# A change to a kernel

A Trainium2 kernel in raw Bass for eight cores. Each change is traced through the code before it is run; then its result is given, and at the end why.

## The inputs

From the reference program:

~~~python
kernel_name = 'mk_xattn_seq_d4_seqx_r4_b9c2e9'
~~~

The reference program's inputs, by name, type and shape, before any split over the cores:

~~~text
x: float32 [8, 256, 256]
ctx_768: float32 [8, 77, 192]
mask_BxS2_if1: int32 [8, 77]
L0_xattn_ln1_g: float32 [256]
L0_xattn_ln1_b: float32 [256]
L0_xattn_ln2_g: float32 [256]
L0_xattn_ln2_b: float32 [256]
L0_xattn_ln3_g: float32 [256]
L0_xattn_ln3_b: float32 [256]
L0_xattn_sa_wq: float32 [256, 1024]
L0_xattn_sa_wk: float32 [256, 1024]
L0_xattn_sa_wv: float32 [256, 1024]
L0_xattn_sa_wo: float32 [1024, 256]
L0_xattn_sa_bo: float32 [256]
L0_xattn_ca_wq: float32 [256, 1024]
L0_xattn_ca_wk: float32 [192, 1024]
L0_xattn_ca_wv: float32 [192, 1024]
L0_xattn_ca_wo: float32 [1024, 256]
L0_xattn_ca_bo: float32 [256]
L0_xattn_ff_w1: float32 [256, 2048]
L0_xattn_ff_b1: float32 [2048]
L0_xattn_ff_w2: float32 [1024, 256]
L0_xattn_ff_b2: float32 [256]
L1_xattn_wq1: float32 [1024, 256]
L1_xattn_wk1: float32 [1024, 256]
L1_xattn_wv1: float32 [1024, 256]
L1_xattn_wo1: float32 [256, 1024]
L1_xattn_bo1: float32 [256]
L1_xattn_wq2: float32 [1024, 256]
L1_xattn_wk2: float32 [1024, 192]
L1_xattn_wv2: float32 [1024, 192]
L1_xattn_wo2: float32 [256, 1024]
L1_xattn_bo2: float32 [256]
L1_xattn_w_geglu: float32 [2048, 256]
L1_xattn_b_geglu: float32 [2048]
L1_xattn_w_ffout: float32 [256, 1024]
L1_xattn_b_ffout: float32 [256]
L1_xattn_ln1_g: float32 [256]
L1_xattn_ln1_b: float32 [256]
L1_xattn_ln2_g: float32 [256]
L1_xattn_ln2_b: float32 [256]
L1_xattn_ln3_g: float32 [256]
L1_xattn_ln3_b: float32 [256]
L2_xattn_Wq: float32 [256, 2048]
L2_xattn_Wk: float32 [192, 2048]
L2_xattn_Wv: float32 [192, 2048]
L2_xattn_Wo: float32 [2048, 256]
L2_xattn_gamma: float32 [256]
L2_xattn_beta: float32 [256]
L3_xattn_ln1_g: float32 [256]
L3_xattn_ln1_b: float32 [256]
L3_xattn_ln2_g: float32 [256]
L3_xattn_ln2_b: float32 [256]
L3_xattn_ln3_g: float32 [256]
L3_xattn_ln3_b: float32 [256]
L3_xattn_Wq1: float32 [256, 1024]
L3_xattn_Wk1: float32 [256, 1024]
L3_xattn_Wv1: float32 [256, 1024]
L3_xattn_Wo1: float32 [1024, 256]
L3_xattn_bo1: float32 [256]
L3_xattn_Wq2: float32 [256, 1024]
L3_xattn_Wk2: float32 [192, 1024]
L3_xattn_Wv2: float32 [192, 1024]
L3_xattn_Wo2: float32 [1024, 256]
L3_xattn_bo2: float32 [256]
L3_xattn_Wff1: float32 [256, 2048]
L3_xattn_bff1: float32 [2048]
L3_xattn_Wff2: float32 [1024, 256]
L3_xattn_bff2: float32 [256]
~~~

## The kernel

This version passes the check below. Parts that the changes do not touch are left out, as marked.

~~~python
import numpy as np
import concourse.bass as bass
from concourse import mybir
F32 = mybir.dt.float32
F32R = mybir.dt.float32r
I32 = mybir.dt.int32
ALU = mybir.AluOpType
ACT = mybir.ActivationFunctionType
AX = mybir.AxisListType
P = 128
NCORES = 8
SEQ, DM = 256, 256
NKEY, DCTX = 77, 192
KEYP = NKEY + 1
HEADS, DH = 16, 64
DATT = HEADS * DH
SCALE = DH ** -0.5
PAIRS = HEADS // 2
DFF = 4 * DM
FFT = DFF // P
MHEADS, MDH = 8, 256
MPAIRS = MHEADS // 2
MSCALE = MDH ** -0.5
JT = SEQ // P
KT = DM // P
CROWS, CT = 96, DCTX // 96
CHUNK = 1024
NSLOT = 12
NSTAGE = 5
NWHOLE = 6
EPS = 1e-5
MASKED = 2.0 ** 127
BLOCKS = 3
PHASES = [("self", 0), ("cross", 0), ("ff", 0), ("self", 1), ("cross", 1), ("ff", 1), ("masked", 0),
          ("self", 2), ("cross", 2), ("ff", 2)]
MASKED_PHASE = 6
EARLY_CONTEXT = MASKED_PHASE + 2
FOLD_AFTER = {1: 0, 2: 1, 4: 2, 5: 3}
FOLD_NAMES = ("MK", "MQ", "MV", "MO")
CHUNKS_OF = {
# ... lines 41 to 45 left out
CONTEXT = ["K0", "V0", "K1", "V1"]
SPLIT_NAMES = [(_g, _n) for _g, (_kind, _) in enumerate(PHASES) for _n in CHUNKS_OF[_kind]]
WHOLE_NAMES = []
# ... lines 49 to 53 left out
WHOLE_AFTER = {7: 6, 20: 1, 22: 2, 23: 1, 25: 1, 26: 3, 31: 4, 39: 3, 40: 1, 44: 3, 48: 3}
STREAM = []
# ... lines 56 to 59 left out
INDEX = {key: i for i, key in enumerate(STREAM)}
NCHUNKS = len(STREAM)
WHOLE = [INDEX[key] for key in WHOLE_NAMES]
SPLIT = [INDEX[key] for key in SPLIT_NAMES]
NTH = {i: n for part in (WHOLE, SPLIT) for n, i in enumerate(part)}
BY_VECTOR = SPLIT[0:3]
BY_POOL = SPLIT[3:]
SPLIT_BY = [18, 22, 27, 36, 40, 45, 48, 54, 54, 54]
def rows_of(i):
    g, name = STREAM[i]
    return CROWS if name[:2] in ("MK", "MV") or (PHASES[g][0] == "cross" and name[0] in "KV") else P
def build(nc, x_in, w_in, ctx_in, mask_in, ln_in, ffb_in, bias_in, mln_in, out):
    def sem(name):
        return nc.alloc_semaphore(name)
    def sb(name, shape, dtype=F32):
        return nc.alloc_sbuf_tensor(name, shape, dtype)
    def ps(name):
        return nc.alloc_psum_tensor(name, [P, 512], F32)
    X = sb("X", [P, JT, DM])
    W = sb("W", [P, NSLOT, 2, CHUNK], F32R)
# ... lines 80 to 98 left out
    V = sb("V", [P, JT, HEADS, DH])
    mv_ = V[0:KEYP, :, :, :].rearrange("p j i d -> p (j i d)")
    Vc = sb("Vc", [NKEY, HEADS, DH])
# ... lines 102 to 105 left out
    oTh, oTl = sb("oTh", [P, 2, SEQ], F32R), sb("oTl", [P, 2, SEQ], F32R)
# ... lines 107 to 114 left out
    bankQ, bankO, bankM, bankA = ps("Q"), ps("O_ps"), ps("M"), ps("A")
# ... lines 116 to 143 left out
    S = {}
# ... lines 145 to 152 left out
        S[kind] = {n: sem(f"{kind}_{n}") for n in names.split()}
    went_on = {nc.gpsimd.engine: sem("pool_went_on"), nc.vector.engine: sem("dve_went_on")}
    def after(eng, semaphore, count):
        if count > 0:
            eng.wait_ge(semaphore, count)
    def hold(eng, semaphore, count):
        eng.wait_ge(semaphore, count)
        eng.sem_inc(went_on[eng.engine], 1)
    def norms(g):
        return sum(PHASES[i][0] != "masked" for i in range(g + 1))
# ... lines 163 to 175 left out
    def split_of(i):
        return (vector_split, 2 * BY_VECTOR.index(i) + 2) if i in BY_VECTOR else (pool_split, BY_POOL.index(i) + 1)
    def high(i):
        return W[0:rows_of(i), NTH[i] % NSLOT, 0, :]
    def low(i):
        return W[0:rows_of(i), NTH[i] % NSLOT, 1, :]
    def staged(i):
        return stage[0:rows_of(i), NTH[i] % NSTAGE, :]
    def stage_arrival(i):
        return stage_loaded[NTH[i] % NSTAGE], 16 * (NTH[i] // NSTAGE + 1)
    def whole(i):
        return W32[0:rows_of(i), NTH[i] % NWHOLE, :]
    def arrive(pe, g, name):
        i = INDEX[g, name]
        if i in WHOLE:
            pe.wait_ge(whole_loaded[NTH[i] % NWHOLE], 16 * (NTH[i] // NWHOLE + 1))
        else:
            pe.wait_ge(*split_of(i))
    def w_tile(g, name, lo, n):
        i = INDEX[g, name]
        return high(i)[:, lo:lo + n], low(i)[:, lo:lo + n]
    def whole_tile(g, name, lo, n):
        return whole(INDEX[g, name])[:, lo:lo + n]
    def product(o, lhs, rhs, start, stop, **kw):
        nc.tensor.matmul(o, lhs[0], rhs[0], start=start, stop=False, **kw)
        nc.tensor.matmul(o, lhs[0], rhs[1], start=False, stop=False, **kw)
        return nc.tensor.matmul(o, lhs[1], rhs[0], start=False, stop=stop, **kw)
    def product_early(pe, terms, late, high_there, low_there, starts=(0,), between=lambda: None):
        low_passes = []
        for n, (o, lhs, rhs, _) in enumerate(terms):
            if n < len(high_there):
                pe.wait_ge(*high_there[n])
            nc.tensor.matmul(o, lhs[0], rhs[0], start=(n in starts), stop=False, skip_group_check=True)
            nc.tensor.matmul(o, *((lhs[1], rhs[0]) if late else (lhs[0], rhs[1])), start=False, stop=False,
                             skip_group_check=True)
        between()
        for n, (o, lhs, rhs, last) in enumerate(terms):
            if n < len(low_there):
                pe.wait_ge(*low_there[n])
            low_passes.append(nc.tensor.matmul(o, *((lhs[0], rhs[1]) if late else (lhs[1], rhs[0])), start=False,
                                               stop=last, skip_group_check=True))
        return low_passes
    hT = [(hTh[:, k, :], hTl[:, k, :]) for k in range(KT)]
    def hT_there(g):
        return [[(semaphore, KT * (norms(g) - 1) + k + 1) for k in range(KT)] for semaphore in (hTh_ready, hT_ready)]
    def hT_tokens(j):
        return [(hTh[:, k, j * P:(j + 1) * P], hTl[:, k, j * P:(j + 1) * P]) for k in range(KT)]
    def turnbank(g):
        return bankM, bankT[1]
    def wholebank(g):
        bank = bankQ if PHASES[g][0] == "ff" else bankT[0]
        return bank[:, :].rearrange("p (k t) -> p k t", k=KT)
    def pe_turn_x(pe, g):
        masked = PHASES[g][0] == "masked"
        source = X if masked else xhat
        for j in range(JT):
            if masked:
                pe.wait_ge(x_done, JT * (g - 1) + j + 1)
            else:
                pe.wait_ge(xhat_ready, JT * (norms(g) - 1) + j + 1)
            for k in range(KT):
                t = nc.tensor.transpose(turnbank(g)[k][:, j * P:(j + 1) * P], source[:, j, k * P:(k + 1) * P],
                                        ident[:, :])
                if j == JT - 1:
                    t.then_inc(xT_ready, 1)
    def weigh_pair(pe, s, p, bank, heads, keys, values, there):
        for k, v in enumerate(values):
            for hh in range(2):
                if k == 0 and hh < len(there):
                    pe.wait_ge(*there[hh])
                m = nc.tensor.matmul(bank[hh * DH:(hh + 1) * DH, 0:SEQ], v[:, 2 * p + hh, :],
                                     probT[0:keys, heads[hh][0], heads[hh][1] + k * SEQ:heads[hh][1] + (k + 1) * SEQ],
                                     start=(k == 0), stop=(k == len(values) - 1), skip_group_check=True)
        m.then_inc(s["o_ready"], 1)
    def o_project(pe, s, g, r, p):
        if p % 4 == 0:
            arrive(pe, g, f"O{p // 4}")
        if p == 0:
            after(pe, x_done, JT * g)
        rhs = w_tile(g, f"O{p // 4}", (p % 4) * DM, DM)
        terms = [(accum[:, j, :], [o[:, p % 2, j * P:(j + 1) * P] for o in (oTh, oTl)], rhs, p == PAIRS - 1)
                 for j in range(JT)]
        product_early(pe, terms, 0, [(s["o_high"], PAIRS * r + p + 1)], [(s["o_split"], PAIRS * r + p + 1)],
                      starts=(0,) if p == 0 else ())[-1].then_inc(s["o_step"], 1)
    def pe_self(pe, g):
        s, r = S["self"], PHASES[g][1]
        def qk(p):
            if p % 2 == 0:
                arrive(pe, g, f"QK{p // 2}")
            if p > 0:
                pe.wait_ge(s["qk_copied"], PAIRS * r + p)
            if p == 0:
                after(pe, fold_done, folded_before(g) - 1)
                if g + 1 == EARLY_CONTEXT:
                    pe.wait_ge(S["cross"]["k_copied"], 2 * r + 1)
            terms = [(bankQ[:, half * SEQ:(half + 1) * SEQ],
                      w_tile(g, f"QK{p // 2}", half * 512 + k * 256 + (p % 2) * P, P), hT[k], k == KT - 1)
                     for k in range(KT) for half in range(2)]
            there = [[signal for signal in part for half in range(2)] for part in hT_there(g)] if p == 0 else ((), ())
            product_early(pe, terms, 1, *there)[-1].then_inc(s["qk_ready"], 1)
        def values(n):
            half, j = n // 2, n % 2
            if j == 0:
                arrive(pe, g, f"V{half}")
            if n == 2 and g + 1 == EARLY_CONTEXT:
                pe.wait_ge(S["cross"]["k_copied"], 2 * r + 2)
            if n == 3:
                after(pe, fold_done, folded_before(g))
            for k in range(KT):
                m = product(valuebank[n][:, :], hT_tokens(j)[k], w_tile(g, f"V{half}", k * 512, 512),
                            start=(k == 0), stop=(k == KT - 1))
            m.then_inc(s["v_ready"], 1)
        def scores(p):
            pe.wait_ge(s["qk_copied"], PAIRS * r + p + 1)
            if p == 0:
                after(pe, fold_done, folded_before(g))
                if g + 1 == EARLY_CONTEXT:
                    pe.wait_ge(S["cross"]["v_copied"], 2 * r + 2)
            else:
                pe.wait_ge(s["p_norm"], HEADS * r + 2 * p - 1)
            u = p % 2
            halves_ = [slice(0, DH), slice(DH, 2 * DH)]
            for j in range(JT):
                for hh, i in enumerate(halves_):
                    m = nc.tensor.matmul(headbank[(2 * p + hh) % 3][:, j * SEQ:(j + 1) * SEQ], qkT[i, u, j * P:(j + 1) * P],
                                         qkT[i, u, SEQ:2 * SEQ], start=True, stop=True)
            m.then_inc(s["s_ready"], 1)
        def turn(h):
            pe.wait_ge(s["p_norm"], HEADS * r + h + 1)
            if h < 2:
                pe.wait_ge(s[("v_by_act", "v_by_dve")[h]], 2 * r + 1)
            else:
                pe.wait_ge(s[("pT_by_act", "pT_by_dve")[h % 2]], PAIRS * r + h // 2)
            for k in range(JT):
                for j in range(JT):
                    t = nc.tensor.transpose(bankT[h % 2][:, k * SEQ + j * P:k * SEQ + (j + 1) * P],
                                            prob[:, h % 2, j * SEQ + k * P:j * SEQ + (k + 1) * P],
                                            ident[:, :])
            t.then_inc(s["pT_ready"], 1)
        def weigh(p):
            after(pe, s["o_split"], PAIRS * r + p)
            if p == 0:
                pe.wait_ge(s["v_by_act"], 2 * r + 2)
                pe.wait_ge(s["v_by_dve"], 2 * r + 2)
            there = [(s[n], PAIRS * r + p + 1) for n in ("pT_by_act", "pT_by_dve")]
            weigh_pair(pe, s, p, bankO, [(0, 0), (1, 0)], P, [V[:, j, :, :] for j in range(JT)], there)
# ... lines 322 to 347 left out
    def cross_keys(pe, g, half):
        s, r = S["cross"], PHASES[g][1]
        arrive(pe, g, f"K{half}")
        if r == 0 and half == 0:
            pe.wait_ge(ctx_loaded, 16)
            pe.wait_ge(ctx_padded, 1)
        for i in range(4):
            for c in range(CT):
                m = nc.tensor.matmul(keybank[half][:, i * KEYP:(i + 1) * KEYP],
                                     whole_tile(g, f"K{half}", c * 512 + i * P, P), ctx[:, c, :],
                                     start=(c == 0), stop=(c == CT - 1))
        m.then_inc(s["k_ready"], 1)
    def cross_valuebank(g, half):
        return bankS[1] if half == 0 else bankS[0] if g == EARLY_CONTEXT else bankA
    def cross_values(pe, g, half):
        s, r = S["cross"], PHASES[g][1]
        arrive(pe, g, f"V{half}")
        for c in range(CT):
            m = nc.tensor.matmul(cross_valuebank(g, half)[0:NKEY, :], ctx[:, c, 0:NKEY],
                                 whole_tile(g, f"V{half}", c * 512, 512), start=(c == 0), stop=(c == CT - 1))
        m.then_inc(s["v_ready"], 1)
    def pe_cross(pe, g):
        s, r = S["cross"], PHASES[g][1]
        def query(p):
            if p % 4 == 0:
                arrive(pe, g, f"Q{p // 4}")
            after(pe, s["q_copied"], PAIRS * r + p - 1)
            terms = [(query_bank(p), w_tile(g, f"Q{p // 4}", k * 512 + (p % 4) * P, P), hT[k], k == KT - 1)
                     for k in range(KT)]
            low = product_early(pe, terms, 1, *(hT_there(g) if p == 0 else ((), ())))
            low[-1].then_inc(s["q_ready"], 1)
        def scores(p):
            if p in (0, PAIRS // 2):
                pe.wait_ge(s["k_copied"], 2 * r + 1 + p // (PAIRS // 2))
            if p >= 2:
                pe.wait_ge(s["p_norm"], PAIRS * r + p - 1)
            if p == 1:
                pe.wait_ge(s["v_copied"], 2 * r + 1)
            u = p % 2
            pe.wait_ge(s["q_copied"], PAIRS * r + p + 1)
            for j in range(JT):
                m = nc.tensor.matmul(bankS[u][:, j * 2 * KEYP:(j + 1) * 2 * KEYP], qkT[:, u, j * P:(j + 1) * P],
                                     kT[:, p, :, :].rearrange("p e c -> p (e c)"), start=True, stop=True)
            m.then_inc(s["s_ready"], 1)
        def turn(p):
            pe.wait_ge(s["p_norm"], PAIRS * r + p + 1)
            if p >= 2:
                pe.wait_ge(s["pT_copied"], PAIRS * r + p - 1)
            turn_quad(p % 2, bankT[p % 2]).then_inc(s["pT_ready"], 1)
        def weigh(p):
            after(pe, s["o_split"], PAIRS * r + p)
            if p == 0:
                pe.wait_ge(s["v_copied"], 2 * r + 2)
                pe.wait_ge(s["k_copied"], 2 * r + 2)
            weigh_pair(pe, s, p, bankO, [(p % 2, 0), (p % 2, SEQ)], NKEY, [Vc[:, :, :]], [(s["pT_copied"], PAIRS * r + p + 1)])
        query(0)
        query(1)
        scores(0)
        query(2)
        scores(1)
        if g != EARLY_CONTEXT:
            pe.wait_ge(x_done, JT * g)
            cross_values(pe, g, 1)
        for p in range(PAIRS):
            turn(p)
            if p + 3 < PAIRS:
                query(p + 3)
            if p == PAIRS - 4:
                scores(PAIRS - 2)
            if 2 <= p != PAIRS - 2:
                o_project(pe, s, g, r, p - 2)
            if p >= 1:
                weigh(p - 1)
            if p == PAIRS - 2:
                o_project(pe, s, g, r, p - 2)
            if p + 2 < PAIRS - 2:
                scores(p + 2)
            elif p == PAIRS - 4:
                scores(PAIRS - 1)
            if p == PAIRS - 3 and g in FOLD_AFTER:
                fold_unit(pe, g, 0)
        weigh(PAIRS - 1)
        o_project(pe, s, g, r, PAIRS - 2)
        o_project(pe, s, g, r, PAIRS - 1)
        pe_fold(pe, g)
    def query_bank(p):
        return qkbank[p % 2][:, 0:SEQ]
    def turn_quad(u, bank):
        for j in range(JT):
            for hh in range(2):
                i, o = 2 * j + hh, quad_of(j, hh)
                t = nc.tensor.transpose(bank[0:NKEY, o * P:(o + 1) * P], prob[:, u, i * NKEY:(i + 1) * NKEY], ident[:, :])
        return t
    def folded_before(g):
        return MPAIRS * sum(i < g for i in FOLD_AFTER)
    def fold_bank(g, u):
        return foldbank["last" if g + 1 == MASKED_PHASE else PHASES[g][0]][u]
    def fold_unit(pe, g, u):
        stage_ = FOLD_AFTER[g]
        name = f"{FOLD_NAMES[stage_]}{u}"
        arrive(pe, g, name)
        bank = fold_bank(g, u)
        if bank is bankA:
            pe.wait_ge(x_done, JT * (g + 1))
        if stage_ > 0 and stage_ != 2:
            pe.wait_ge(fold_done, MPAIRS * (stage_ - 1) + u + 1)
        if stage_ in (0, 2):
            for i in range(4):
                for c in range(CT):
                    m = nc.tensor.matmul(bank[:, i * KEYP:(i + 1) * KEYP], whole_tile(g, name, c * 512 + i * P, P),
                                         ctx[:, c, :], start=(c == 0), stop=(c == CT - 1))
        elif stage_ == 1:
            for k in range(KT):
                for hh in range(2):
                    i = 2 * k + hh
                    for d in range(2):
                        m = nc.tensor.matmul(bank[:, i * KEYP:(i + 1) * KEYP],
                                             whole_tile(g, name, (2 * hh + d) * DM + k * P, P),
                                             foldT[:, 4 * u + 2 * hh + d, :], start=(d == 0), stop=(d == 1))
        else:
            for hh in range(2):
                for d in range(2):
                    m = nc.tensor.matmul(bank[0:KEYP, hh * DM:(hh + 1) * DM], foldT[:, 4 * u + 2 * hh + d, :],
                                         whole_tile(g, name, (2 * hh + d) * DM, DM), start=(d == 0), stop=(d == 1))
        m.then_inc(fold_ready, 1)
    def pe_fold(pe, g):
        if g in FOLD_AFTER:
            for u in range(1, MPAIRS):
                fold_unit(pe, g, u)
        if g + 1 < len(PHASES):
            pe_turn_x(pe, g + 1)
    def pe_ff(pe, g):
# ... lines 480 to 494 left out
        def down(i):
            if i % 4 == 0:
                arrive(pe, g, f"D{i // 4}")
            if i == 0:
                after(pe, x_done, JT * g)
            rhs = w_tile(g, f"D{i // 4}", (i % 4) * DM, DM)
            terms = [(accum[:, j, :], [f[:, i % 2, j * P:(j + 1) * P] for f in (qkh, qkl)], rhs, i == FFT - 1)
                     for j in range(JT)]
            product_early(pe, terms, 0, [(s["f_high"], FFT * r + i + 1)], [(s["f_split"], FFT * r + i + 1)],
                          starts=(0,) if i == 0 else ())[-1].then_inc(s["f_step"], 1)
        up(0)
        up(1)
# ... lines 507 to 514 left out
    def pe_masked(pe, g):
        s = S["masked"]
        def scores(u):
            if u == 0:
                pe.wait_ge(fold_done, MPAIRS * 2)
                pe.wait_ge(mask_ready, 3)
            if u >= 2:
                pe.wait_ge(fold_done, MPAIRS * 3 + 2)
            for j in range(JT):
                o = scorebank[u][:, j * 2 * KEYP:(j + 1) * 2 * KEYP]
                for k in range(KT):
                    if u == 0 and j == 0:
                        pe.wait_ge((xT_by_act, xT_by_dve)[k], 1)
                    nc.tensor.matmul(o, xT[:, k, j * P:(j + 1) * P],
                                     mkT[:, 4 * u + 2 * k:4 * u + 2 * k + 2, :].rearrange("p i c -> p (i c)"),
                                     start=(j == 0 and k == 0), stop=False, skip_group_check=True)
                m = nc.tensor.matmul(o, ones[:, :], maskrow[:, :, :].rearrange("p e c -> p (e c)"), start=False, stop=True,
                                     skip_group_check=True)
            m.then_inc(s["s_ready"], 1)
        def turn(u):
            pe.wait_ge(s["p_norm"], u + 1)
            if u == 1:
                pe.wait_ge(xT_by_dve, 1)
            after(pe, s["pT_copied"], u - 1)
            turn_quad(u % 2, maskedbank[u % 2]).then_inc(s["pT_ready"], 1)
        def weigh(u):
            if u == 0:
                pe.wait_ge(fold_done, MPAIRS * 4)
            pe.wait_ge(s["pT_copied"], u + 1)
            for j in range(JT):
                for hh in range(2):
                    i = quad_of(j, hh)
                    m = nc.tensor.matmul(accum[:, j, :], probT[0:NKEY, u % 2, i * P:(i + 1) * P],
                                         mv_[0:NKEY, (2 * u + hh) * MDH:(2 * u + hh + 1) * MDH],
                                         start=(u == 0 and j == 0 and hh == 0), stop=(u == MPAIRS - 1 and hh == 1),
                                         skip_group_check=True)
            m.then_inc(s["o_step"], 1)
        scores(0)
        scores(1)
        scores(2)
        for u in range(MPAIRS):
            turn(u)
            if u + 3 < MPAIRS:
                scores(u + 3)
            if u >= 1:
                weigh(u - 1)
        weigh(MPAIRS - 1)
        cross_keys(pe, EARLY_CONTEXT, 0)
        cross_values(pe, EARLY_CONTEXT, 0)
        cross_values(pe, EARLY_CONTEXT, 1)
        cross_keys(pe, EARLY_CONTEXT, 1)
        pe_turn_x(pe, g + 1)
    def copy(o, i):
        return nc.scalar.activation(o, i, ACT.Copy)
    def act_split(act, i, halves_=range(2)):
        for half in halves_:
            if half == 0:
                act.wait_ge(*stage_arrival(i))
            part = slice(half * CHUNK // 2, (half + 1) * CHUNK // 2)
            copy(high(i)[:, part], staged(i)[:, part]).then_inc(vector_high, 1)
    def act_hT_high(act, g):
        for k in range(KT):
            act.wait_ge(xT_ready, KT * g + k + 1)
            source = turnbank(g)[k][:, 0:SEQ]
            if k > 0:
                act.wait_ge(hT32_ready, KT * (norms(g) - 1) + 1)
            gain, offset = gain_of(g, k)
            i = nc.scalar.activation(hTh[:, k, :], source, ACT.Identity, scale=gain, bias=offset)
            i.then_inc(hTh_ready, 1)
    def act_x_copy(act, g):
        act.wait_ge(xT_ready, KT * g + 1)
        copy(xT[:, 0, :], turnbank(g)[0][:, 0:SEQ]).then_inc(xT_by_act, 1)
    def act_o_high(act, s, r, p, bank=bankO):
        act.wait_ge(s["o_ready"], PAIRS * r + p + 1)
        after(act, s["o_step"], PAIRS * r + p - 1)
        copy(oTh[:, p % 2, :], bank[:, 0:SEQ]).then_inc(s["o_high"], 1)
    def act_bias(act, g):
        n = norms(g) + 1
        if PHASES[g][0] != "masked" and n < norms(len(PHASES) - 1):
            after(act, xb_done, n - 1)
            act.dma_start(bias[:, n % 2, :], bias_in[n:n + 1, :].partition_broadcast(P)).then_inc(bias_loaded[n % 2], 16)
    def act_k_copy(act, r, half):
        s = S["cross"]
        if half == 0:
            act.wait_ge(keys_zeroed, 1)
        act.wait_ge(s["k_ready"], 2 * r + half + 1)
        for e in range(2):
            i = copy(*key_columns(half, e))
        i.then_inc(s["k_copied"], 1)
    def act_cross_v(act, g, half):
        s, r = S["cross"], PHASES[g][1]
        act.wait_ge(s["v_ready"], 2 * r + half + 1)
        copy(Vc[:, 8 * half:8 * half + 8, :], bank_pairs(cross_valuebank(g, half), NKEY)).then_inc(s["v_copied"], 1)
    def act_self(act, g):
        s, r = S["self"], PHASES[g][1]
        c = S["cross"]
        def qk_copy(p):
            act.wait_ge(s["qk_ready"], PAIRS * r + p + 1)
            after(act, s["s_ready"], PAIRS * r + p - 1)
            nc.scalar.activation(qkT[:, p % 2, 0:SEQ], bankQ[:, 0:SEQ], ACT.Copy, scale=SCALE)
            copy(qkT[:, p % 2, SEQ:512], bankQ[:, SEQ:512]).then_inc(s["qk_copied"], 1)
        def v_copy(n):
            half, j = n // 2, n % 2
            act.wait_ge(s["v_ready"], 4 * r + n + 1)
            copy(value_columns(P, j, half), bank_pairs(valuebank[n], P)).then_inc(s["v_by_act"], 1)
        def exps(h):
            act.wait_ge(s["max_ready"], HEADS * r + h + 1)
            u, hh = h // 2 % 2, h % 2
            bank = headbank[h % 3]
            for j in range(JT):
                e = nc.scalar.activation(bank[:, j * SEQ:(j + 1) * SEQ],
                                         bank[:, j * SEQ:(j + 1) * SEQ], ACT.Exp,
                                         bias=negmax[:, hh, j:j + 1], accum_out=sums[:, u, 2 * hh + j:2 * hh + j + 1])
            e.then_inc(s["exp_done"], 1)
        def pT_copy(h):
            act.wait_ge(s["pT_ready"], HEADS * r + h + 1)
            after(act, s["o_ready"], PAIRS * r + h // 2)
            copy(probT[:, h % 2, :], bankT[h % 2][:, :]).then_inc(s["pT_by_act"], 1)
        qk_copy(0)
        if g == 0:
# ... lines 635 to 637 left out
        qk_copy(1)
        exps(1)
        v_copy(2)
        for p in range(PAIRS):
            pT_copy(2 * p)
            if p + 1 < PAIRS:
                exps(2 * p + 2)
            if p + 2 < PAIRS:
                qk_copy(p + 2)
            if p + 1 < PAIRS:
                exps(2 * p + 3)
            if p + 2 == PAIRS and g + 1 != EARLY_CONTEXT:
                act_k_copy(act, r, 0)
            act_o_high(act, s, r, p)
        if g + 1 != EARLY_CONTEXT:
            act_cross_v(act, g + 1, 0)
        act_hT_high(act, g + 1)
        if g + 1 != EARLY_CONTEXT:
            act_k_copy(act, r, 1)
        act_bias(act, g)
    def value_columns(keys, j, half):
        return V[0:keys, j, 8 * half:8 * half + 8, :]
    def bank_pairs(bank, keys):
        return bank[0:keys, :].rearrange("p (i d) -> p i d", i=8)
    def key_columns(half, e):
        rows_ = slice(e * DH, (e + 1) * DH)
        return (kT[rows_, half * 4:(half + 1) * 4, e, :],
                keybank[half][rows_, 0:4 * KEYP].rearrange("p (i c) -> p i c", i=4))
    def act_cross(act, g):
        s, r = S["cross"], PHASES[g][1]
        def q_copy(p):
            act.wait_ge(s["q_ready"], PAIRS * r + p + 1)
            after(act, s["s_ready"], PAIRS * r + p - 1)
            nc.scalar.activation(qkT[:, p % 2, 0:SEQ], query_bank(p), ACT.Copy, scale=SCALE)\
                .then_inc(s["q_copied"], 1)
        def exps(p):
            act.wait_ge(s["max_ready"], PAIRS * r + p + 1)
            for j in range(JT):
                e = exp_tiles(p % 2, bankS[p % 2], j)
            e.then_inc(s["exp_done"], 1)
        q_copy(0)
        q_copy(1)
        exps(0)
        q_copy(2)
        exps(1)
        for p in range(PAIRS):
            if p == PAIRS - 3:
                exps(p + 1)
            if p == 0:
                if g != EARLY_CONTEXT:
                    act_cross_v(act, g, 1)
            elif p < PAIRS - 3:
                exps(p + 1)
            if p + 3 < PAIRS:
                q_copy(p + 3)
            if p >= 1:
                act_o_high(act, s, r, p - 1)
            if p == PAIRS - 3:
                exps(p + 2)
        act_fold(act, g, lambda: act_o_high(act, s, r, PAIRS - 1), ACT.Gelu)
        act_bias(act, g)
    def exp_tiles(u, bank, j):
        for hh in range(2):
            i = 2 * j + hh
            scores = bank[:, i * KEYP:i * KEYP + NKEY]
            e = nc.scalar.activation(scores, scores, ACT.Exp, bias=negmax[:, u, i:i + 1], accum_out=sums[:, u, i:i + 1])
        return e
    def quad_of(j, hh):
        return 2 * hh + j
    def act_fold(act, g, before_last=lambda: None, table=None):
        def load_table():
            if table is not None:
                nc.scalar.activation(warm[:, 1:2], warm[:, 0:1], table)
        def fold_copy(u):
            stage_ = FOLD_AFTER[g]
            act.wait_ge(fold_ready, MPAIRS * stage_ + u + 1)
            source = fold_bank(g, u)
            if stage_ == 3:
                i = copy(mv_[:, 512 * u:512 * (u + 1)], source[0:KEYP, :])
            else:
                i = nc.scalar.activation((mkT if stage_ == 1 else foldT)[:, 4 * u:4 * u + 4, :],
                                         source[:, 0:4 * KEYP].rearrange("p (i c) -> p i c", i=4), ACT.Copy,
                                         scale=MSCALE if stage_ == 1 else 1.0)
            i.then_inc(fold_done, 1)
        folds = g in FOLD_AFTER
        if folds:
            fold_copy(0)
        before_last()
        load_table()
        if folds:
            fold_copy(1)
            fold_copy(2)
        if g + 1 == MASKED_PHASE:
            act_x_copy(act, g + 1)
        elif g + 1 < len(PHASES):
            act_hT_high(act, g + 1)
        if folds:
            fold_copy(3)
    def act_ff(act, g):
        s, r = S["ff"], PHASES[g][1]
        if r == 0:
            act.wait_ge(consts_loaded, 32)
        def gelu(i):
            act.wait_ge(s["g_ready"], FFT * r + i + 1)
            after(act, s["f_ready"], FFT * r + i - 1)
            nc.scalar.activation(prob[:, i % 2, 0:SEQ], gatebank[i % 3][:, 0:SEQ], ACT.Gelu,
                                 bias=ffb[:, r, FFT + i:FFT + i + 1]).then_inc(s["gelu_done"], 1)
        def f_high(i):
            act.wait_ge(s["f_ready"], FFT * r + i + 1)
            after(act, s["f_step"], FFT * r + i - 1)
            copy(qkh[:, i % 2, 0:SEQ], upbank[i % 3][:, 0:SEQ]).then_inc(s["f_high"], 1)
        for i in range(FFT):
            gelu(i)
            f_high(i)
        act_fold(act, g, table=ACT.Exp if g + 1 < len(PHASES) else None)
        act_bias(act, g)
    def act_masked(act, g):
        s = S["masked"]
        def exps(u):
            act.wait_ge(s["max_ready"], u + 1)
            for j in range(JT):
                e = exp_tiles(u % 2, scorebank[u], j)
            e.then_inc(s["exp_done"], 1)
        for u in range(MPAIRS):
            exps(u)
        act_k_copy(act, BLOCKS - 1, 0)
        act_cross_v(act, EARLY_CONTEXT, 0)
        act_cross_v(act, EARLY_CONTEXT, 1)
        act_k_copy(act, BLOCKS - 1, 1)
        act_hT_high(act, g + 1)
    def minus(o, a, high_):
        return nc.vector.tensor_tensor(o, a, high_.bitcast(F32), ALU.subtract)
    def dve_split(dve, i, halves_=range(2)):
        for half in halves_:
            dve.wait_ge(vector_high, 2 * BY_VECTOR.index(i) + half + 1)
            part = slice(half * CHUNK // 2, (half + 1) * CHUNK // 2)
            minus(low(i)[:, part], staged(i)[:, part], high(i)[:, part]).then_inc(vector_split, 1)
    def dve_stats(dve, n, written):
        for j in range(JT):
            hold(dve, *written(j))
            nc.vector.bn_stats(bnst[:, j, :], X[:, j, :]).then_inc(bn_ready, 1)
        for j in range(JT):
            hold(dve, bn_ready, JT * n + j + 1)
            nc.vector.bn_aggr(mv[:, j, :], bnst[:, j, :]).then_inc(ln_stats, 1)
        dve.wait_ge(ln_stats, JT * (n + 1))
        nc.vector.tensor_scalar(veps[:, :], mv[:, :, 1], EPS, None, ALU.add).then_inc(ln_eps, 1)
    def dve_xhat(dve, g):
        dve.wait_ge(rstd_ready, g + 1)
        for j in range(JT):
            nc.vector.tensor_scalar(xhat[:, j, :], X[:, j, :], mv[:, j, 0:1], rstd[:, j:j + 1],
                                    ALU.subtract, ALU.mult).then_inc(xhat_ready, 1)
    def gain_of(g, k):
        kind, blk = PHASES[g]
        row = blk * 3 + ("self", "cross", "ff").index(kind)
        return lnT[:, 0, row, k:k + 1], lnT[:, 1, row, k:k + 1]
    def gain_of(g, k):
        kind, blk = PHASES[g]
        row = blk * 3 + ("self", "cross", "ff").index(kind)
        return lnT[:, 0, row, k:k + 1], lnT[:, 1, row, k:k + 1]
    def dve_hT_low(dve, g):
        hT32 = wholebank(g)
        for k in reversed(range(KT)):
            if k == KT - 1:
                dve.wait_ge(xT_ready, KT * (g + 1))
            else:
                dve.wait_ge(hTh_ready, KT * (norms(g) - 1) + k + 1)
            nc.vector.tensor_scalar(hT32[:, k, :], turnbank(g)[k][:, 0:SEQ], *gain_of(g, k), ALU.mult, ALU.add)\
                .then_inc(hT32_ready, 1)
        hold(dve, hT32_ready, KT * norms(g))
        for k in range(KT):
            dve.wait_ge(hTh_ready, KT * (norms(g) - 1) + k + 1)
            minus(hTl[:, k, :], hT32[:, k, :], hTh[:, k, :]).then_inc(hT_ready, 1)
    def dve_norm_into(dve, g):
        if PHASES[g][0] == "masked":
            dve.wait_ge(xT_ready, KT * (g + 1))
            nc.vector.tensor_copy(xT[:, 1, :], turnbank(g)[1][:, 0:SEQ]).then_inc(xT_by_dve, 1)
        else:
            dve_stats(dve, g, lambda j: (x_done, JT * (g - 1) + j + 1))
            dve_xhat(dve, g)
            dve_hT_low(dve, g)
    def dve_mask(dve):
        dve.wait_ge(consts_loaded, 32)
        for e in range(2):
            i = nc.vector.tensor_scalar(mask32[:, e, 0:NKEY], maskint[:, :], 0.0, 1.0, ALU.not_equal, ALU.subtract)
        i.then_inc(mask_ready, 1)
        dve.wait_ge(mask_ready, 1)
        nc.vector.tensor_scalar(maskrow[:, :, :], mask32[:, :, :], MASKED, None, ALU.mult).then_inc(mask_ready, 1)
        nc.vector.tensor_copy(ones[:, :], ones32[:, :]).then_inc(mask_ready, 1)
    def dve_o_low(dve, s, r, p, bank=bankO):
        dve.wait_ge(s["o_high"], PAIRS * r + p + 1)
        minus(oTl[:, p % 2, :], bank[:, 0:SEQ], oTh[:, p % 2, :]).then_inc(s["o_split"], 1)
    def dve_residual(dve, g, step, count):
        dve.wait_ge(step, count)
        dve.wait_ge(xb_done, norms(g))
        for j in range(JT):
            nc.vector.tensor_tensor(X[:, j, :], accum[:, j, :], X[:, j, :], ALU.add).then_inc(x_done, 1)
    def dve_self(dve, g):
        s, r = S["self"], PHASES[g][1]
        c = S["cross"]
        def maxima(h):
            dve.wait_ge(s["s_ready"], PAIRS * r + h // 2 + 1)
            nc.vector.tensor_reduce(negmax[:, h % 2, 0:JT], headbank[h % 3][:, :].rearrange("p (j k) -> p j k", j=JT),
                                    AX.X, ALU.max, negate=True).then_inc(s["max_ready"], 1)
        def v_copy(n):
            half, j = n // 2, n % 2
            dve.wait_ge(s["v_ready"], 4 * r + n + 1)
            nc.vector.tensor_copy(value_columns(P, j, half), bank_pairs(valuebank[n], P)).then_inc(s["v_by_dve"], 1)
        def normalise(h):
            u, at = h // 2 % 2, slice(2 * (h % 2), 2 * (h % 2) + 2)
            dve.wait_ge(s["exp_done"], HEADS * r + h + 1)
            nc.vector.reciprocal(rsum[:, u, at], sums[:, u, at]).then_inc(s["sum_inv"], 1)
            dve.wait_ge(s["sum_inv"], HEADS * r + h + 1)
            after(dve, s["pT_ready"], HEADS * r + h - 1)
            nc.vector.tensor_tensor(prob[:, h % 2, :].rearrange("p (j k) -> p j k", j=JT),
                                    headbank[h % 3][:, :].rearrange("p (j k) -> p j k", j=JT),
                                    rsum[:, u, at].unsqueeze(2).broadcast_to([P, JT, SEQ]), ALU.mult)\
                .then_inc(s["p_norm"], 1)
        def pT_copy(h):
            dve.wait_ge(s["pT_ready"], HEADS * r + h + 1)
            after(dve, s["o_ready"], PAIRS * r + h // 2)
            nc.vector.tensor_copy(probT[:, h % 2, :], bankT[h % 2][:, :]).then_inc(s["pT_by_dve"], 1)
        if g == 0:
            dve_split(dve, BY_VECTOR[2])
        v_copy(1)
        maxima(0)
        maxima(1)
        normalise(0)
        v_copy(3)
        for p in range(PAIRS):
            normalise(2 * p + 1)
            if p > 0:
                dve_o_low(dve, s, r, p - 1)
            if p + 1 < PAIRS:
                maxima(2 * p + 2)
                maxima(2 * p + 3)
            pT_copy(2 * p + 1)
            if p + 1 < PAIRS:
                normalise(2 * p + 2)
        dve_o_low(dve, s, r, PAIRS - 1)
        dve_residual(dve, g, s["o_step"], PAIRS * (r + 1))
        dve_stats(dve, g + 1, lambda j: (x_done, JT * g + j + 1))
        dve_xhat(dve, g + 1)
        dve_hT_low(dve, g + 1)
        if g == 0:
            dve_mask(dve)
    def quad(u):
        return prob[:, u, 0:4 * NKEY].rearrange("p (i k) -> p i k", i=4)
    def bank_quad(bank):
        return bank[:, 0:4 * KEYP].rearrange("p (i k) -> p i k", i=4)[:, :, 0:NKEY]
    def dve_cross(dve, g):
        s, r = S["cross"], PHASES[g][1]
        def maxima(p):
            dve.wait_ge(s["s_ready"], PAIRS * r + p + 1)
            nc.vector.tensor_reduce(negmax[:, p % 2, :], bank_quad(bankS[p % 2]), AX.X, ALU.max, negate=True)\
                .then_inc(s["max_ready"], 1)
        def pT_copy(p):
            after(dve, s["o_ready"], PAIRS * r + p - 1)
            pT_copy_quad(dve, s, PAIRS * r, p, bankT[p % 2])
        def normalise(p):
            after(dve, s["pT_ready"], PAIRS * r + p - 1)
            normalise_quad(dve, s, PAIRS * r, p, bankS[p % 2])
        maxima(0)
        maxima(1)
        normalise(0)
        normalise(1)
        for p in range(PAIRS):
            if 1 < p < PAIRS - 3:
                maxima(p + 1)
            if p == PAIRS - 3:
                maxima(p + 2)
                normalise(p + 1)
            pT_copy(p)
            if p == 0:
                maxima(2)
            elif p < PAIRS - 3:
                normalise(p + 1)
            if p == PAIRS - 4:
                maxima(p + 2)
            if p >= 1:
                dve_o_low(dve, s, r, p - 1)
            if p == PAIRS - 3:
                normalise(p + 2)
        dve_o_low(dve, s, r, PAIRS - 1)
        dve_residual(dve, g, s["o_step"], PAIRS * (r + 1))
        dve_norm_into(dve, g + 1)
    def normalise_quad(dve, s, done, p, bank):
        dve.wait_ge(s["exp_done"], done + p + 1)
        nc.vector.reciprocal(rsum[:, p % 2, :], sums[:, p % 2, :]).then_inc(s["sum_inv"], 1)
        dve.wait_ge(s["sum_inv"], done + p + 1)
        nc.vector.tensor_tensor(quad(p % 2), bank_quad(bank), rsum[:, p % 2, :].unsqueeze(2).broadcast_to([P, 4, NKEY]),
                                ALU.mult).then_inc(s["p_norm"], 1)
    def pT_copy_quad(dve, s, done, p, bank):
        dve.wait_ge(s["pT_ready"], done + p + 1)
        nc.vector.tensor_copy(probT[0:NKEY, p % 2, :], bank[0:NKEY, :]).then_inc(s["pT_copied"], 1)
    def dve_ff(dve, g):
        s, r = S["ff"], PHASES[g][1]
        def gate(i):
            dve.wait_ge(s["a_ready"], FFT * r + i + 1)
            dve.wait_ge(s["gelu_done"], FFT * r + i + 1)
            a = upbank[i % 3][:, 0:SEQ]
            nc.vector.scalar_tensor_tensor(a, a, ffb[:, r, i:i + 1], prob[:, i % 2, 0:SEQ], ALU.add, ALU.mult)\
                .then_inc(s["f_ready"], 1)
        def f_low(i):
            dve.wait_ge(s["f_high"], FFT * r + i + 1)
            minus(qkl[:, i % 2, 0:SEQ], upbank[i % 3][:, 0:SEQ], qkh[:, i % 2, 0:SEQ]).then_inc(s["f_split"], 1)
        for i in range(FFT):
            gate(i)
# ... lines 945 to 948 left out
    def dve_masked(dve, g):
        s = S["masked"]
        def maxima(u):
            dve.wait_ge(s["s_ready"], u + 1)
            if u >= 2:
                dve.wait_ge(s["exp_done"], u - 1)
            nc.vector.tensor_reduce(negmax[:, u % 2, :], bank_quad(scorebank[u]), AX.X, ALU.max, negate=True)\
                .then_inc(s["max_ready"], 1)
        def normalise(u):
            after(dve, s["pT_ready"], u - 1)
            normalise_quad(dve, s, 0, u, scorebank[u])
        def pT_copy(u):
            after(dve, s["o_step"], u - 1)
            pT_copy_quad(dve, s, 0, u, maskedbank[u % 2])
# ... lines 963 to 967 left out
        for u in range(MPAIRS):
# ... lines 969 to 971 left out
            if u + 2 < MPAIRS:
                normalise(u + 2)
        dve.wait_ge(s["o_step"], MPAIRS)
        for j in range(JT):
            nc.vector.tensor_tensor(X[:, j, :], accum[:, j, :], X[:, j, :], ALU.add).then_inc(s["r_ready"], 1)
# ... lines 977 to 990 left out
    def pool_rsqrt(pool, g):
        hold(pool, ln_eps, g + 1)
        nc.gpsimd.tensor_tensor(rstd[:, :], veps[:, :], halves[:, :], ALU.pow).then_inc(rstd_ready, 1)
    def pool_bias(pool, g):
        n = norms(g) - 1
        hold(pool, xhat_ready, JT * (n + 1))
        hold(pool, bias_loaded[n % 2], 16 * (n // 2 + 1))
        nc.gpsimd.tensor_tensor(X[:, :, :], X[:, :, :], bias[:, n % 2:n % 2 + 1, :].broadcast_to([P, JT, DM]), ALU.add)\
            .then_inc(xb_done, 1)
    def pool_stream(pool, chunks, between):
        def high_load(i):
            n = BY_POOL.index(i)
            pool.wait_ge(*stage_arrival(i))
            if NTH[i] >= NSLOT:
                pool.wait_ge(*released(SPLIT[NTH[i] - NSLOT]))
            pool.dma_start(high(i), staged(i)).then_inc(high_loaded[n % NSTAGE], 16)
# ... lines 1007 to 1016 left out
    def pool_between(pool, g):
        kind = PHASES[g][0]
        if kind != "masked":
            pool_bias(pool, g)
    PE = {"self": pe_self, "cross": pe_cross, "ff": pe_ff, "masked": pe_masked}
    ACTE = {"self": act_self, "cross": act_cross, "ff": act_ff, "masked": act_masked}
    DVE = {"self": dve_self, "cross": dve_cross, "ff": dve_ff, "masked": dve_masked}
    x_tiles = x_in.rearrange("(t p) d -> p t d", p=P)
    out_tiles = out.rearrange("(t p) d -> p t d", p=P)
    with nc.Block() as block:
# ... lines 1027 to 1051 left out
        def _(pool):
# ... lines 1053 to 1055 left out
            nc.gpsimd.memset(mask32[:, :, :], 0.0).then_inc(consts_made, 1)
            nc.gpsimd.memset(ctx[:, :, NKEY:KEYP], 0.0).then_inc(ctx_padded, 1)
            nc.gpsimd.memset(kT[:, :, :, :], 0.0).then_inc(keys_zeroed, 1)
            pool.wait_ge(consts_made, 2)
# ... lines 1060 to 1070 left out
        def _(act):
            act.dma_start(X[:, 1, :], x_tiles[:, 1, :]).then_inc(x_loaded[1], 16)
            act.dma_start(lnT[:, :, :, :], ln_in).then_inc(ln_loaded, 16)
            act.dma_start(ctx[:, :, 0:NKEY], ctx_in).then_inc(ctx_loaded, 16)
            act.wait_ge(warm_made, 1)
            nc.scalar.activation(warm[:, 1:2], warm[:, 0:1], ACT.Exp)
            act_split(act, BY_VECTOR[0])
            act.wait_ge(ln_loaded, 16)
            act_hT_high(act, 0)
            act_split(act, BY_VECTOR[1])
            for g, (kind, _) in enumerate(PHASES):
                ACTE[kind](act, g)
        @block.vector
        def _(dve):
            nc.vector.memset(warm[:, :], 0.0).then_inc(warm_made, 1)
            dve_stats(dve, 0, lambda j: (x_loaded[j], 16))
            dve_xhat(dve, 0)
            dve_split(dve, BY_VECTOR[0])
            dve.wait_ge(ln_loaded, 16)
            dve_hT_low(dve, 0)
            dve_split(dve, BY_VECTOR[1])
            for g, (kind, _) in enumerate(PHASES):
                DVE[kind](dve, g)
        @block.tensor
        def _(pe):
            pe.wait_ge(consts_made, 3)
            pe_turn_x(pe, 0)
            for g, (kind, _) in enumerate(PHASES):
                PE[kind](pe, g)
def side_by_side(parts):
    c = np.concatenate(parts, axis=1)
    return np.concatenate([c, c[:P - len(c)]]) if len(c) < P else c
def chunks_of_phase(kind, w):
    def cols(m, rows, lo, n):
        return [m[k:k + rows, lo:lo + n] for k in range(0, len(m), rows)]
    def tall(m, n):
        return side_by_side([m[P * (4 * n + i):P * (4 * n + i + 1)] for i in range(4)])
# ... lines 1108 to 1132 left out
def kernel(**inputs):
# ... lines 1134 to 1165 left out
    args = [nc.dram_tensor(n, per_core[0][n].shape, mybir.dt.from_np(per_core[0][n].dtype), kind="ExternalInput").ap()
            for n in order]
    out = nc.dram_tensor("out", (SEQ, DM), F32, kind="ExternalOutput").ap()
# ... lines 1169 to 1172 left out
~~~

## The check

Each version is built for the chip and then run in the instruction-level simulator with its race detector on. The run must end, and the outputs must be finite and agree with the reference within bounds. A version can fail by a data race, a semaphore race, a deadlock, NaN or inf, wrong values, a read of memory that it has not written, or a refusal by the build. The simulator fills memory that was never written with NaN and refuses most reads of bytes that still belong to an earlier tile. The race detector takes semaphore waits and drains, with what follows from them, as order. Queue order serves between TensorE's matmuls and transposes, except in the row-tile case below; on another engine it does not order a compute instruction's write after an earlier compute instruction's read, whatever the distance. It also counts as data races, when nothing orders them, two engines on one PSUM bank and 32-partition quadrant, reads included; two matmuls from different row tiles of one tiling mode into one bank and quadrant; and two Pool instructions in which different Q7 cores both read or both write the same 16 partitions, the cores being counted from each operand's start partition. A wait on an engine's compute instruction covers its earlier compute instructions. Most reads of SBUF or PSUM bytes last written under another tensor's name are refused, padding included.

## Change 1, to the kernel above

~~~diff
--- before.py
+++ after.py
@@ -238,12 +238,12 @@
                                         ident[:, :])
                 if j == JT - 1:
                     t.then_inc(xT_ready, 1)
-    def weigh_pair(pe, s, p, bank, heads, keys, values, there):
+    def weigh_pair(pe, s, p, bank, heads, keys, values, there, at=0):
         for k, v in enumerate(values):
             for hh in range(2):
                 if k == 0 and hh < len(there):
                     pe.wait_ge(*there[hh])
-                m = nc.tensor.matmul(bank[hh * DH:(hh + 1) * DH, 0:SEQ], v[:, 2 * p + hh, :],
+                m = nc.tensor.matmul(bank[hh * DH:(hh + 1) * DH, at:at + SEQ], v[:, 2 * p + hh, :],
                                      probT[0:keys, heads[hh][0], heads[hh][1] + k * SEQ:heads[hh][1] + (k + 1) * SEQ],
                                      start=(k == 0), stop=(k == len(values) - 1), skip_group_check=True)
         m.then_inc(s["o_ready"], 1)
@@ -395,11 +395,12 @@
                 pe.wait_ge(s["pT_copied"], PAIRS * r + p - 1)
             turn_quad(p % 2, bankT[p % 2]).then_inc(s["pT_ready"], 1)
         def weigh(p):
-            after(pe, s["o_split"], PAIRS * r + p)
+            after(pe, s["o_split"], PAIRS * r + p - 1)
             if p == 0:
                 pe.wait_ge(s["v_copied"], 2 * r + 2)
                 pe.wait_ge(s["k_copied"], 2 * r + 2)
-            weigh_pair(pe, s, p, bankO, [(p % 2, 0), (p % 2, SEQ)], NKEY, [Vc[:, :, :]], [(s["pT_copied"], PAIRS * r + p + 1)])
+            weigh_pair(pe, s, p, bankO, [(p % 2, 0), (p % 2, SEQ)], NKEY, [Vc[:, :, :]], [(s["pT_copied"], PAIRS * r + p + 1)],
+                       p % 2 * SEQ)
         query(0)
         query(1)
         scores(0)
@@ -408,25 +409,22 @@
         if g != EARLY_CONTEXT:
             pe.wait_ge(x_done, JT * g)
             cross_values(pe, g, 1)
-        for p in range(PAIRS):
-            turn(p)
-            if p + 3 < PAIRS:
-                query(p + 3)
-            if p == PAIRS - 4:
-                scores(PAIRS - 2)
-            if 2 <= p != PAIRS - 2:
-                o_project(pe, s, g, r, p - 2)
-            if p >= 1:
-                weigh(p - 1)
-            if p == PAIRS - 2:
-                o_project(pe, s, g, r, p - 2)
-            if p + 2 < PAIRS - 2:
-                scores(p + 2)
-            elif p == PAIRS - 4:
-                scores(PAIRS - 1)
-            if p == PAIRS - 3 and g in FOLD_AFTER:
-                fold_unit(pe, g, 0)
-        weigh(PAIRS - 1)
+        query(3)
+        for a in range(0, PAIRS, 2):
+            for p in (a, a + 1):
+                if p + 2 < PAIRS:
+                    scores(p + 2)
+                turn(p)
+            for p in (a, a + 1):
+                if p + 4 < PAIRS:
+                    query(p + 4)
+            for p in (a, a + 1):
+                if p >= 2:
+                    o_project(pe, s, g, r, p - 2)
+            for p in (a, a + 1):
+                weigh(p)
+        if g in FOLD_AFTER:
+            fold_unit(pe, g, 0)
         o_project(pe, s, g, r, PAIRS - 2)
         o_project(pe, s, g, r, PAIRS - 1)
         pe_fold(pe, g)
@@ -584,10 +582,10 @@
     def act_x_copy(act, g):
         act.wait_ge(xT_ready, KT * g + 1)
         copy(xT[:, 0, :], turnbank(g)[0][:, 0:SEQ]).then_inc(xT_by_act, 1)
-    def act_o_high(act, s, r, p, bank=bankO):
+    def act_o_high(act, s, r, p, bank=bankO, at=0):
         act.wait_ge(s["o_ready"], PAIRS * r + p + 1)
         after(act, s["o_step"], PAIRS * r + p - 1)
-        copy(oTh[:, p % 2, :], bank[:, 0:SEQ]).then_inc(s["o_high"], 1)
+        copy(oTh[:, p % 2, :], bank[:, at:at + SEQ]).then_inc(s["o_high"], 1)
     def act_bias(act, g):
         n = norms(g) + 1
         if PHASES[g][0] != "masked" and n < norms(len(PHASES) - 1):
@@ -675,26 +673,30 @@
             for j in range(JT):
                 e = exp_tiles(p % 2, bankS[p % 2], j)
             e.then_inc(s["exp_done"], 1)
+        def o_high(p):
+            act_o_high(act, s, r, p, at=p % 2 * SEQ)
         q_copy(0)
         q_copy(1)
         exps(0)
         q_copy(2)
         exps(1)
-        for p in range(PAIRS):
-            if p == PAIRS - 3:
-                exps(p + 1)
-            if p == 0:
-                if g != EARLY_CONTEXT:
-                    act_cross_v(act, g, 1)
-            elif p < PAIRS - 3:
-                exps(p + 1)
-            if p + 3 < PAIRS:
-                q_copy(p + 3)
-            if p >= 1:
-                act_o_high(act, s, r, p - 1)
-            if p == PAIRS - 3:
-                exps(p + 2)
-        act_fold(act, g, lambda: act_o_high(act, s, r, PAIRS - 1), ACT.Gelu)
+        if g != EARLY_CONTEXT:
+            act_cross_v(act, g, 1)
+        q_copy(3)
+        for a in range(0, PAIRS, 2):
+            for p in (a, a + 1):
+                if p + 2 < PAIRS:
+                    exps(p + 2)
+            for p in (a, a + 1):
+                if p + 4 < PAIRS:
+                    q_copy(p + 4)
+            if a + 2 < PAIRS:
+                o_high(a)
+                o_high(a + 1)
+        def last_high():
+            o_high(PAIRS - 2)
+            o_high(PAIRS - 1)
+        act_fold(act, g, ahead_of_all=last_high, table=ACT.Gelu)
         act_bias(act, g)
     def exp_tiles(u, bank, j):
         for hh in range(2):
@@ -704,7 +706,7 @@
         return e
     def quad_of(j, hh):
         return 2 * hh + j
-    def act_fold(act, g, before_last=lambda: None, table=None):
+    def act_fold(act, g, ahead_of_all=lambda: None, table=None):
         def load_table():
             if table is not None:
                 nc.scalar.activation(warm[:, 1:2], warm[:, 0:1], table)
@@ -720,9 +722,9 @@
                                          scale=MSCALE if stage_ == 1 else 1.0)
             i.then_inc(fold_done, 1)
         folds = g in FOLD_AFTER
+        ahead_of_all()
         if folds:
             fold_copy(0)
-        before_last()
         load_table()
         if folds:
             fold_copy(1)
@@ -823,9 +825,9 @@
         dve.wait_ge(mask_ready, 1)
         nc.vector.tensor_scalar(maskrow[:, :, :], mask32[:, :, :], MASKED, None, ALU.mult).then_inc(mask_ready, 1)
         nc.vector.tensor_copy(ones[:, :], ones32[:, :]).then_inc(mask_ready, 1)
-    def dve_o_low(dve, s, r, p, bank=bankO):
+    def dve_o_low(dve, s, r, p, bank=bankO, at=0):
         dve.wait_ge(s["o_high"], PAIRS * r + p + 1)
-        minus(oTl[:, p % 2, :], bank[:, 0:SEQ], oTh[:, p % 2, :]).then_inc(s["o_split"], 1)
+        minus(oTl[:, p % 2, :], bank[:, at:at + SEQ], oTh[:, p % 2, :]).then_inc(s["o_split"], 1)
     def dve_residual(dve, g, step, count):
         dve.wait_ge(step, count)
         dve.wait_ge(xb_done, norms(g))
@@ -896,28 +898,26 @@
         def normalise(p):
             after(dve, s["pT_ready"], PAIRS * r + p - 1)
             normalise_quad(dve, s, PAIRS * r, p, bankS[p % 2])
+        def o_low(p):
+            dve_o_low(dve, s, r, p, at=p % 2 * SEQ)
         maxima(0)
         maxima(1)
         normalise(0)
         normalise(1)
-        for p in range(PAIRS):
-            if 1 < p < PAIRS - 3:
-                maxima(p + 1)
-            if p == PAIRS - 3:
-                maxima(p + 2)
-                normalise(p + 1)
-            pT_copy(p)
-            if p == 0:
-                maxima(2)
-            elif p < PAIRS - 3:
-                normalise(p + 1)
-            if p == PAIRS - 4:
-                maxima(p + 2)
-            if p >= 1:
-                dve_o_low(dve, s, r, p - 1)
-            if p == PAIRS - 3:
-                normalise(p + 2)
-        dve_o_low(dve, s, r, PAIRS - 1)
+        for a in range(0, PAIRS, 2):
+            if a + 2 < PAIRS:
+                maxima(a + 2)
+            if a > 0:
+                o_low(a - 1)
+            pT_copy(a)
+            if a + 3 < PAIRS:
+                maxima(a + 3)
+            pT_copy(a + 1)
+            for p in (a + 2, a + 3):
+                if p < PAIRS:
+                    normalise(p)
+            o_low(a)
+        o_low(PAIRS - 1)
         dve_residual(dve, g, s["o_step"], PAIRS * (r + 1))
         dve_norm_into(dve, g + 1)
     def normalise_quad(dve, s, done, p, bank):
~~~

### Trace

1. Hunks in the diff's order.
- `weigh_pair` gains `at=0`; the output becomes `bank[hh * DH:(hh + 1) * DH, at:at + SEQ]`.
- `pe_cross.weigh`: the `o_split` wait falls from `PAIRS * r + p` to `PAIRS * r + p - 1`; output column `p % 2 * SEQ` of `bankO`.
- The `pe_cross` loop goes by twos: scores and turns, queries, projections, then two weighs; `fold_unit(pe, g, 0)` moves after the loop; `query(3)` moves ahead of it.
- `act_o_high` gains `at`.
- `act_cross`: loop by twos; `act_cross_v` and `q_copy(3)` ahead of it; the last two `o_high` go through `last_high`.
- `act_fold`: `before_last` becomes `ahead_of_all`, run before `fold_copy(0)`.
- `dve_o_low` gains `at`.
- `dve_cross`: loop by twos, over `maxima`, `pT_copy`, `normalise`, `o_low`.

2. Shapes and other callers. `bankO` comes from `ps`, `[P, 512]` F32, 2048 bytes per partition, which is one whole bank. `at` is 0 or 256, so columns 0:256 or 256:512 are in bounds. The self phase calls `weigh_pair`, `act_o_high` and `dve_o_low` without `at`, so it keeps columns 0:256. `act_ff` passes `table=` by name, so the rename does not reach it. Both halves lie in the same bank and on the same four quadrants (partitions 0:64 and 64:128).

3. Does a `start=True` in one half harm the other? The Trainium skill's PSUM page says a first matmul clears written bits over the whole bank on its quadrants, but not the data. Here `values` is `[Vc[:, :, :]]`, so k is only 0, each matmul has start and stop, and nothing accumulates in `bankO`. The finished half keeps its data, so values are unharmed by the bits.

4. Does the PE reach the first weighs, or is there a cycle? Phase g=1, r=0.
- PE: query 0, 1, scores 0, query 2 (`q_copied` >= 1), scores 1, cross_values, query 3 (`q_copied` >= 2).
- ACT: q_copy 0, 1, exps 0, q_copy 2 (`s_ready` >= 1), exps 1, `act_cross_v`, q_copy 3 (`s_ready` >= 2). All are produced by the PE items above.
- a=0: scores(2) needs `p_norm` >= 1 and `q_copied` >= 3; turn(0) needs `p_norm` >= 1; scores(3) needs `p_norm` >= 2 and `q_copied` >= 4; turn(1). DVE has done normalise 0 and 1 beforehand.
- query(4) needs `q_copied` >= 3, query(5) >= 4. Both are met.
- DVE a=0: maxima(2) at `s_ready` 3, pT_copy(0), maxima(3) at 4, pT_copy(1), then normalise 2 and 3 after exps 2 and 3, then o_low(0) at `o_high` 1.
- weigh(0) needs `pT_copied` 1, weigh(1) needs 2. Both come from DVE before it waits on ACT's exps. No cycle.

5. A middle trip, a=2. DVE: maxima(4), then o_low(1), which waits `o_high` >= 2. ACT reaches o_high(1) after q_copy(5) (`q_ready` 6, `s_ready` 4), all earlier on the PE. PE scores(4) needs `p_norm` 3, which normalise(2) gives before o_low(0). o_project(0) and o_project(1) need `o_split` 1 and 2. ACT o_high(2) needs `o_step` >= 1, from o_project(0), which precedes weigh(2). No cycle here either.

6. The last trip, a=6. The PE does turns 6 and 7, o_project 4 and 5, weighs 6 and 7, then a fold where there is one, then o_project 6 and 7. ACT's `last_high` waits `o_ready` 7 and 8 and `o_step` 5 and 6, all issued by then. The DVE ends with o_low(5), pT_copy 6 and 7, o_low(6), o_low(7). The `foldbank` table is in lines left out; nothing is concluded from it.

7. Reuse of a half: may weigh(2) overwrite columns 0:256 before o_low(0) has read them? weigh(2) waits `o_split` >= 1. Moreover o_project(1), earlier on the PE, waits `o_split` >= 2, so both earlier reads have ended before weigh(2). The even weigh is therefore ordered against every earlier bank reader, the odd half included.

8. The odd weigh against the reader of the even half, at a=0. weigh(0) ends with `m.then_inc(s["o_ready"], 1)`, giving `o_ready` = 1. ACT's o_high(0) waits only `o_ready` >= 1 (`after(act, s["o_step"], PAIRS * r + p - 1)` has count -1, so no wait in r=0) and reads `bankO[:, 0:256]`. PE weigh(1) waits `o_split` >= 0, which is no wait, and `pT_copied` >= 2; it writes `bankO[:, 256:512]`. Does anything order these two?
- weigh(1) before o_high(0): that would need `o_ready` >= 2, or something produced after weigh(1), in ACT's earlier waits. The last of those are `max_ready` 4, `q_ready` 6 and `s_ready` 4, all from work ahead of weigh(1). No.
- o_high(0) before weigh(1): it would need an `o_high` or `o_split` wait of 1 between weigh(0) and weigh(1). The next lines on the PE are the matmuls of weigh(1); pT_copy(1) on the DVE waits for no `o_high`. No.
The columns are disjoint, but the bank and quadrants are one. The skill's PSUM page says different addresses in one bank and quadrant still collide between TensorE writes and ScalarE reads. The old wait, `o_split` >= p, put o_low(0) before weigh(1); the lowered count removed that.

9. A second pair: o_low(0) against o_high(1). ACT issues `o_high(a)` and `o_high(a + 1)` consecutively; o_high(1) waits `o_ready` >= 2 and no o_split. The DVE's o_low(0) waits `o_high` >= 1 and reads columns 0:256 of `bankO` while ACT may read columns 256:512. No `o_high` >= 2 wait precedes o_low(0) on the DVE. Reads on two engines in one bank count as well, so this is also unordered.

10. Repetition: for a=2 weigh(3) waits `o_split` >= 2, already covered by o_project(1), and o_high(2) waits `o_ready` >= 3 and `o_step` >= 1. The same pair is open in every trip and every cross phase.

11. Other slots: normalise(2) writes `prob` slot 0 after `pT_ready` >= 1; turn(2) writes `bankT[0]` after `pT_copied` >= 1. pT_copy(2) overwrites `probT` slot 0 after `o_ready` >= 1. Each closes.

12. Weighing. No deadlock was found, and the values would come out right if the bank could be shared. The faults are the PSUM bank accesses of steps 8 and 9, met in the first cross phase. Neither depends on a rare schedule, since no chain of waits exists in either direction. The forecast is a data race, first between weigh(1) on the PE and o_high(0) on ACT in `bankO`.

Verdict before the run: it fails with a data race (chance of passing: 4 in 100).

### Result

The version failed with a data race.

~~~text
PsumBankConflict: PSUM bank conflict (core 0): Activation READ(O_ps) and the earlier PE WRITE(O_ps) both use PSUM bank 5, partitions 0-31, and nothing orders them: the earlier instruction is PE instruction #379 and engine Activation is only synchronized with PE instructions through #378.
Prior Instruction I-3327 :  PE Matmult wait:S[cross_pT_copied]>=2 out=[dt.float32@O_ps_set+256:[[512, 64], [1, 256]]] in=[dt.float32@probT_set+512:[[1024, 77], [1, 256]], dt.float32@Vc_set+128:[[1024, 77], [1, 64]]] start_tensor_calc=True stop_tensor_calc=True tile_size=(128, 64) tile_position=(0, 0) 
Current Instruction I-805 : ACT Activation wait:S[cross_o_ready]>=1 out=[dt.float32r@oTh_set:[[512, 128], [1, 256]]] in=[dt.float32@O_ps_set:[[512, 128], [1, 256]], 0, 1, 0] func=ActivationFunctionType.Copy  update:S[cross_o_high]++1
~~~

## Trying a fix

Step 8 found it: PE #379 is weigh(1), with `O_ps_set+256`; ACT I-805, waiting `cross_o_ready` 1, is o_high(0). Step 9 is its twin. Readers need both weighs, then both `o_high`. Likely also, `fold_copy(0)`, now outside `o_high`'s chain, leaves its bank unordered against reuse.

~~~diff
--- before.py
+++ after.py
@@ -675,4 +675,5 @@
             e.then_inc(s["exp_done"], 1)
         def o_high(p):
+            act.wait_ge(s["o_ready"], PAIRS * r + (p | 1) + 1)
             act_o_high(act, s, r, p, at=p % 2 * SEQ)
         q_copy(0)
@@ -723,7 +724,7 @@
             i.then_inc(fold_done, 1)
         folds = g in FOLD_AFTER
-        ahead_of_all()
         if folds:
             fold_copy(0)
+        ahead_of_all()
         load_table()
         if folds:
@@ -900,4 +901,5 @@
             normalise_quad(dve, s, PAIRS * r, p, bankS[p % 2])
         def o_low(p):
+            dve.wait_ge(s["o_high"], PAIRS * r + (p | 1) + 1)
             dve_o_low(dve, s, r, p, at=p % 2 * SEQ)
         maxima(0)
~~~

`o_ready` 2 puts both weighs before either ACT read, and `o_high` 2 puts both ACT reads before o_low(0); o_project(1) holds weigh(2) until both lows end. No cycle arises: o_high(3) needs `o_step` 2, whose o_low(1) comes earlier on the DVE. `fold_unit(pe, g, 0)` precedes o_project(6), so `fold_copy(0)` can go first. The left-out bank tables and chunk releases remain the risk. Chance of passing: 88 in 100.

The patched version passed the check.

The pass confirms that `o_ready` and `o_high` counts rounded up to the pair close steps 8 and 9, without deadlock; the patched version was not run on a chip. It cures the fault. It gives up o_high(0) beside weigh(1), o_low(0) beside o_high(1), and the change's `last_high` ahead of `fold_copy(0)`. That last item, the middle hunk of the patch, in `act_fold`, rested on a guess at left-out bank tables, and no run tested it alone.

## Why change 1 failed

The rule, from the check's text and the skill's PSUM page: two engines on one PSUM bank and quadrant need an order, whatever the columns. Before the change `o_split >= p` held weigh(1) until o_low(0) had read.

A chip is exposed too: the skill page measured PSUM_COLLISION, with wrong read data, for TensorE writes against ScalarE reads at disjoint columns. This pair was not run there.

The trace in hindsight. Step 8 decided it, and the message confirms it. Step 9's second pair, o_low(0) against o_high(1), is sound by the code, though the failing run stopped before reporting it; the patched version orders it by waiting for both `o_high` counts. The trace missed a third pair: weigh(1) on the PE writes the bank while o_low(0) on the DVE may read it, since `o_high` >= 1 says nothing of weigh(1); the same waits close it. Step 4 words one point wrongly: the DVE has already waited for exps 0 and 1 when it does pT_copy 0 and 1, and only exps 2 and 3 are awaited later. That leaves its finding of no cycle as it was. Step 6 left the `foldbank` table, in left-out lines, open. The results do not settle it, because the patched version also put `fold_copy(0)` back ahead of the last two `o_high`. The failing run did not test steps 4 to 6 to the end; the patched version ran to the end with the PE's order of steps 4 to 6 and stricter waits on ACT and the DVE.

To carry over. When a change places two results side by side in one PSUM bank and quadrant and lowers a wait to match, check that every engine reading one half is ordered against the other engines' writes and reads of the other half: disjoint columns do not separate engines.
